# A change to a kernel

A Trainium2 kernel in Tile. Each change is traced through the code before it is run; then its result is given, and at the end why.

## The inputs

From the reference program:

~~~python
kernel_name = 'mk_gnn_ffn_d4_gnn_r16_ae2ca6'
~~~

The reference program's inputs, by name, type and shape:

~~~text
x: float32 [3125, 256]
src: int32 [100000]
dst: int32 [100000]
edge_attr_2: float32 [100000, 2]
edge_attr_3: float32 [100000, 3]
edge_weight: float32 [100000]
L0_gnn_W: float32 [256, 256]
L0_gnn_b: float32 [256]
L0_gnn_W1: float32 [256, 256]
L0_gnn_b1: float32 [256]
L0_gnn_W2: float32 [256, 256]
L0_gnn_b2: float32 [256]
L0_ffn_router_w: float32 [8, 256]
L0_ffn_w1: float32 [8, 256, 256]
L0_ffn_b1: float32 [8, 256]
L0_ffn_w2: float32 [8, 256, 256]
L0_ffn_b2: float32 [8, 256]
L1_gnn_W_forward: float32 [64, 256]
L1_gnn_W_reverse: float32 [64, 256]
L1_gnn_attn_forward: float32 [1, 4, 64]
L1_ffn_Wr: float32 [256, 8]
L1_ffn_br: float32 [8]
L1_ffn_ln_g: float32 [8, 256]
L1_ffn_ln_b: float32 [8, 256]
L1_ffn_W1: float32 [8, 256, 1024]
L1_ffn_b1: float32 [8, 1024]
L1_ffn_W2: float32 [8, 1024, 256]
L1_ffn_b2: float32 [8, 256]
L2_gnn_W: float32 [256, 256]
L2_gnn_a_src: float32 [8, 32]
L2_gnn_a_dst: float32 [8, 32]
L2_gnn_edge_W: float32 [256, 3]
L2_gnn_edge_b: float32 [256]
L2_gnn_bias: float32 [256]
L2_ffn_Wg: float32 [8, 256]
L2_ffn_bg: float32 [8]
L2_ffn_W1: float32 [8, 1024, 256]
L2_ffn_b1: float32 [8, 1024]
L2_ffn_W2: float32 [8, 256, 1024]
L2_ffn_b2: float32 [8, 256]
L3_gnn_W: float32 [3, 256, 256]
L3_gnn_b: float32 [3, 256]
L3_ffn_gate_w: float32 [256, 8]
L3_ffn_gate_b: float32 [8]
L3_ffn_w1: float32 [8, 256, 1024]
L3_ffn_b1: float32 [8, 1024]
L3_ffn_w2: float32 [8, 1024, 256]
L3_ffn_b2: float32 [8, 256]
~~~

## The kernel

This version passes the check below. Parts that the changes do not touch are left out, as marked.

~~~python
import math
from contextlib import ExitStack, contextmanager
import concourse.bass as bass
import concourse.tile as tile
from concourse import mybir
from concourse._compat import with_exitstack
from concourse.bass import ds
from concourse import bass_isa
F32 = mybir.dt.float32
BF16 = mybir.dt.bfloat16
I32 = mybir.dt.int32
AF = mybir.ActivationFunctionType
# ... lines 13 to 19 left out
P = 128
# ... lines 21 to 24 left out
NE = 8
# ... lines 26 to 28 left out
CH = 4
G = CH * P
NU = (E + NT * (G - 1)) // G
NCK = NU * CH
SB = 8
NB = (NU + SB - 1) // SB
NUP = NB * SB
NBLK = NT * NT
NKB = (E // P + NBLK + NT * (CH - 1)) // CH * CH
# ... lines 38 to 42 left out
USUAL_NKB = 1104
# ... lines 44 to 54 left out
class Net:
# ... lines 56 to 73 left out
        self.before = const.tile([P, P], F32, name="before")
        nc.vector.tensor_scalar(self.before, jmp, 0.0, None, op0=OP.is_gt)
# ... lines 76 to 101 left out
    def layernorm(self, src, dst):
# ... lines 103 to 108 left out
        for t0 in range(0, NT, 5):
# ... lines 110 to 114 left out
            if dst is not None:
# ... lines 116 to 118 left out
    def copy(self, k, out, in_):
        if k % 2:
            self.nc.vector.tensor_copy(out, in_)
        else:
            self.nc.scalar.copy(out, in_)
    def transposed(self, src, dst, psum, n=NT):
        nc = self.nc
        for t in range(n):
# ... lines 127 to 129 left out
            self.copy(t, dst[:, :, t * P : (t + 1) * P], ps)
# ... lines 131 to 138 left out
    def one_hots(self, pool, name, out, of, n, bufs=2):
# ... lines 140 to 149 left out
    def in_order(self, *engines):
        traced = self.nc.cur_bb.bb.instructions
        before = traced[-1] if len(traced) else None
        yield
        start = next((i + 1 for i in reversed(range(len(traced))) if traced[i] is before), 0)
# ... lines 155 to 164 left out
    def load_regs(self, engine, of, u, n, after, most=NT - 1):
# ... lines 166 to 168 left out
        if after is not None:
# ... lines 170 to 172 left out
    def load_reg(self, engine, u, after, of=None, most=NT - 1):
        return self.load_regs(engine, self.tid if of is None else of, u, 1, after, most)[0]
# ... lines 175 to 178 left out
    def sort_edges(self):
        nc, tc, a = self.nc, self.tc, self.a
        with tc.tile_pool(name="sg", bufs=1) as keep:
            with ExitStack() as st:
                early = st.enter_context(tc.tile_pool(name="sr", bufs=1))
                with tc.tile_pool(name="sd", bufs=1) as pool, \
                        tc.tile_pool(name="sd_ps", bufs=1, space=PSUM) as psum:
# ... lines 186 to 193 left out
                    with tc.tile_pool(name="st", bufs=1) as gpool:
# ... lines 195 to 197 left out
                with tc.tile_pool(name="dg", bufs=1) as pool, \
                        tc.tile_pool(name="dg_ps", bufs=1, space=PSUM) as psum:
# ... lines 200 to 203 left out
    def table_of_edges(self, dst_i):
        nc, tc, a = self.nc, self.tc, self.a
        self.table_d = self.dram.tile([E + G, 8], F32, name="sorted_d")
        with tc.tile_pool(name="te", bufs=1) as pool:
            pay = pool.tile([EP, EC, 8], F32, name="pay_d")
            at = pool.tile([EP, EC, 3], F32, name="at")
            nc.sync.dma_start(out=at, in_=a["edge_attr_3"])
            nc.scalar.copy(pay[:, :, 0:3], at)
            at2 = pool.tile([EP, EC, 2], F32, name="at2")
            nc.sync.dma_start(out=at2, in_=a["edge_attr_2"])
            nc.scalar.copy(pay[:, :, 6:8], at2)
# ... lines 215 to 240 left out
    def sort_by_dst(self):
# ... lines 242 to 244 left out
        with tc.tile_pool(name="rx", bufs=1) as pool, tc.tile_pool(name="rx_ps", bufs=1, space=PSUM) as psum:
            one = pool.tile([EP, EC], F32, name="rx_one")
            nc.vector.memset(one, 1.0)
            for i in range(3):
# ... lines 249 to 259 left out
                for b in range(B):
# ... lines 261 to 264 left out
                    nc.scalar.copy(cnt[:, b : b + 1], cs[:, EC - 1 : EC])
# ... lines 266 to 383 left out
    def edge_rows(self, pool):
# ... lines 385 to 393 left out
        NH = NUP // 2
# ... lines 395 to 399 left out
        pen = pool.tile([NH, 2, G + 4], F32, name="tb_m", bufs=2)
        nc.vector.memset(pen, 0.0)
        nc.vector.tensor_tensor(pen[:, :, : G + 1], co[:, :, : G + 1], co[:, :, 1:], op=OP.is_equal)
        nc.vector.tensor_tensor(pen[:, :, G + 1 : G + 3], co[:, :, 0:2], co[:, :, G:], op=OP.is_equal)
        nc.vector.tensor_scalar(pen, pen, 1.0, BIG, op0=OP.subtract, op1=OP.mult)
        for i in range(2):
            nc.sync.dma_start(out=self.pens[i * NH : (i + 1) * NH], in_=pen[:, i])
# ... lines 407 to 409 left out
    def rows_of_edges(self, pool, psum):
# ... lines 411 to 414 left out
        for src, dst, n in ((er[:, :NCK], self.lo_rows, NCK), (er[:, NCK:], self.att_rows, NCK * 9)):
            for c0 in range(0, n, P):
# ... lines 417 to 420 left out
                self.copy(i, row[:m], pt[:m])
# ... lines 422 to 424 left out
    def ranks(self, keep, pool):
# ... lines 426 to 439 left out
        nc.scalar.copy(pay[:, :, 0], lo)
        nc.scalar.copy(pay[:, :, 1], self.lo_d)
        nc.scalar.copy(pay[:, :, 2], self.w_g)
        nc.scalar.copy(pay[:, :, 3:5], raw[:, :, 6:8])
        table = self.dram.tile([P * NKB, 5], F32, name="chunks")
        part = NKB // 20
        blank = pool.tile([P, part, 5], F32, name="tb_blank")
        nc.vector.memset(blank[:, :, 0:2], -1.0)
        nc.vector.memset(blank[:, :, 2:5], 0.0)
        for q in range(20):
            nc.scalar.dma_start(
                out=table.rearrange("(p c) w -> p c w", p=P)[:, q * part : (q + 1) * part, :], in_=blank)
        with tc.tile_pool(name="tb_ps", bufs=1, space=PSUM) as psum:
# ... lines 453 to 571 left out
    def degrees(self, pool, psum):
# ... lines 573 to 579 left out
        nc.scalar.copy(numbers, self.iota)
# ... lines 581 to 591 left out
        for c0 in range(0, NCK, JB):
# ... lines 593 to 599 left out
            nc.scalar.copy(oh[:, :, 0, :], eq)
# ... lines 601 to 631 left out
    def blocks(self):
# ... lines 633 to 635 left out
        with tc.tile_pool(name="bk", bufs=1) as pool, tc.tile_pool(name="bo", bufs=4) as op, \
                tc.tile_pool(name="bk_ps", bufs=4, space=PSUM) as psum:
# ... lines 638 to 649 left out
            for h in range(4):
                k0, k1 = h * N2, min((h + 1) * N2, NKB)
                pb = psum.tile([P, N2], F32, name="bk_ps", bufs=1)
                for q in range(BQ):
                    ge = op.tile([BP, N2], F32, name="bk_ge", bufs=2)
                    nc.vector.tensor_scalar(ge[:, : k1 - k0], ki[:BP, k0:k1], f[:, q : q + 1], None, op0=OP.is_ge)
                    nc.tensor.matmul(pb[:, : k1 - k0], self.ones[:BP], ge[:, : k1 - k0], start=q == 0, stop=q == BQ - 1)
                ge = op.tile([NT, N2], F32, name="bk_get", bufs=2)
                nc.vector.tensor_scalar(ge[:, : k1 - k0], ki[:NT, k0:k1], f1, None, op0=OP.is_ge)
                pl = psum.tile([1, N2], F32, name="bk_pl", bufs=1)
                nc.tensor.matmul(pl[:, : k1 - k0], self.ones[:NT, 0:1], ge[:, : k1 - k0], start=True, stop=True)
                nc.vector.tensor_scalar(til[:, k0:k1], pl[:, : k1 - k0], 1.0, None, op0=OP.subtract)
                end = op.tile([P, N2], F32, name="bk_end", bufs=2)
                nc.vector.tensor_scalar(end[:, : k1 - k0], ki[:, k0:k1], self.n_chunks, 1.0,
                                        op0=OP.is_ge, op1=OP.subtract)
                nc.vector.tensor_tensor(bid[:, 1 + k0 : 1 + k1], pb[:, : k1 - k0], end[:, : k1 - k0], op=OP.add)
# ... lines 666 to 672 left out
            self.tiles = self.dram.tile([1, NKB + NKB // CH], I32, name="tiles")
# ... lines 674 to 679 left out
            nc.scalar.copy(numbers, self.iota)
# ... lines 681 to 683 left out
            def build(k0, k1):
                last.clear()
                ch = op.tile([P, 240, 5], F32, name="ch", bufs=2)
                o = nc.sync.dma_start(out=ch[:, : k1 - k0, :],
                                      in_=self.chunks.rearrange("(p c) w -> p c w", p=P)[:, k0:k1, :])
# ... lines 689 to 692 left out
                def nodes(k):
                    n = min(4, k1 - k)
# ... lines 695 to 704 left out
                for k in range(k0, k1):
                    c = (k - k0) % 4
                    if c == 0:
                        if k + 4 < k1:
# ... lines 709 to 715 left out
                    new = carry if k == k1 - 1 else op.tile([P, 2, P], F32, name="bk_acc", bufs=40)
# ... lines 717 to 724 left out
            def whole(k0, k1):
                for _ in build(k0, k1):
# ... lines 727 to 749 left out
            with ExitStack() as more:
                for k0, k1 in TAILS:
                    more.enter_context(tc.If(n > k0))
                    whole(k0, k1)
    def first_layer(self):
        nc, tc, a = self.nc, self.tc, self.a
        self.xw = self.dram.tile([P, NT, D], F32, name="xw")
        with tc.tile_pool(name="l0x", bufs=2) as xp, tc.tile_pool(name="l0xps", bufs=2, space=PSUM) as psum:
# ... lines 758 to 760 left out
            for t in range(NT):
# ... lines 762 to 767 left out
                self.copy(t, xT, ps)
# ... lines 769 to 772 left out
                self.copy(t + 1, y, py)
                nc.sync.dma_start(out=self.xw[:, t, :], in_=y)
    def gcn(self):
        nc, tc, a = self.nc, self.tc, self.a
        with ExitStack() as st:
# ... lines 778 to 791 left out
            with tc.tile_pool(name="l0h", bufs=1) as hp, \
                    tc.tile_pool(name="l0hps", bufs=2, space=PSUM) as psum:
# ... lines 794 to 796 left out
                for t in range(NT):
# ... lines 798 to 800 left out
                    pa = psum.tile([P, D], F32, name="ps_a")
# ... lines 802 to 828 left out
    def logits(self, pool, psum, xT, rw, bias):
# ... lines 830 to 838 left out
        if bias is None:
# ... lines 840 to 896 left out
    def slots(self, pool, keep, psum, oh1, oh2):
# ... lines 898 to 903 left out
        pc = psum.tile([P, NT, NE], F32, name="ps_c", bufs=1)
        nc.tensor.matmul(pc.rearrange("p t e -> p (t e)"), self.upto, bf, start=True, stop=True)
# ... lines 906 to 923 left out
        nc.vector.tensor_tensor(row, run.rearrange("p e t -> p t e"), pc, op=OP.add)
# ... lines 925 to 927 left out
        slot = pool.tile([P, 2, NT], F32, name="sl_s")
# ... lines 929 to 993 left out
    def experts(self, eid, tok, to, xrows, ybuf, pre, b, F, act, usual, scale_shift=None, gated=False):
# ... lines 995 to 998 left out
        with ExitStack() as st:
# ... lines 1000 to 1006 left out
            def group(u):
# ... lines 1008 to 1016 left out
                if scale_shift is not None:
# ... lines 1018 to 1026 left out
                for k in range(2):
# ... lines 1028 to 1030 left out
                    if scale_shift is None:
                        self.copy(k, xe[:, k, :], pt)
# ... lines 1033 to 1083 left out
    def moe(self, layer):
        nc, tc, a = self.nc, self.tc, self.a
        with ExitStack() as st:
            xp = st.enter_context(tc.tile_pool(name="ex", bufs=1, side="right"))
            xrows, ybuf = self.xrows[layer], self.ybuf[layer]
            with tc.tile_pool(name="exn", bufs=1) as np_, \
                    tc.tile_pool(name="exps", bufs=2, space=PSUM) as psum:
# ... lines 1091 to 1116 left out
            with tc.tile_pool(name="ey", bufs=2, side="right") as yp:
# ... lines 1118 to 1126 left out
    def attention(self):
        nc, tc, a = self.nc, self.tc, self.a
        O, H = 64, 4
# ... lines 1130 to 1133 left out
        QS = 4
        with ExitStack() as st:
# ... lines 1136 to 1142 left out
            with tc.tile_pool(name="l1x", bufs=1) as xp, \
                    tc.tile_pool(name="l1t", bufs=4) as tp, \
                    tc.tile_pool(name="l1xps", bufs=2, space=PSUM) as psum:
                ch = xp.tile([P, NKB, 5], F32, name="ch")
                nc.sync.dma_start(out=ch, in_=self.chunks.rearrange("(p c) w -> p c w", p=P))
                for k0 in range(0, NKB, P):
# ... lines 1149 to 1152 left out
                    nc.scalar.copy(row[:n], pt[:n])
                    nc.scalar.dma_start(out=rows[k0 : k0 + n], in_=row[:n])
                nc.scalar.copy(lo, ch[:, :, 1])
                nc.scalar.copy(ab, ch[:, :, 3:5])
# ... lines 1157 to 1160 left out
                at = xp.tile([O, H], F32, name="at")
# ... lines 1162 to 1173 left out
                for t in range(NT):
# ... lines 1175 to 1178 left out
                    self.copy(t, table[:, t, :], ps)
            late = st.enter_context(tc.tile_pool(name="l1e", bufs=1))
            ex = late.tile([P, NKB, H], F32, name="ex")
# ... lines 1182 to 1185 left out
            def settle(k0, k1, i):
                e = ex[:, k0:k1, :]
                nc.vector.scalar_tensor_tensor(e, e, 0.2, e, op0=OP.mult, op1=OP.max)
                no = late.tile([P, NKB - USUAL_NKB], F32, name="none")
                nc.vector.tensor_scalar(no[:, : k1 - k0], lo[:, k0:k1], 0.0, -BIG, op0=OP.is_lt, op1=OP.mult)
                nc.vector.tensor_tensor(e, e, no[:, : k1 - k0, None].to_broadcast([P, k1 - k0, H]), op=OP.add)
                nc.vector.tensor_reduce(top[:, i, :], e.rearrange("p c h -> p h c"), AX.X, OP.max)
            with tc.tile_pool(name="l1g", bufs=6) as gp, tc.tile_pool(name="l1m", bufs=4) as mp, \
                    tc.tile_pool(name="l1gps", bufs=4, space=PSUM) as psum:
                def messages(q0, q1, parts):
                    done = {}
                    for i, (k0, k1) in parts.items():
                        done[k1 // CH - 1] = (k0, k1, i)
                    ohs, gs, regs, last = {}, {}, {}, {}
                    for q in range(q0, q1 + 2):
# ... lines 1201 to 1215 left out
                        if q0 <= q - 2 < q1:
# ... lines 1217 to 1224 left out
                            nc.scalar.copy(ex[:, k : k + CH, :], m[:, :, O:])
                            nc.sync.dma_start(out=stash[q - 2], in_=m)
                            if q - 2 in done:
                                settle(*done[q - 2])
                part = USUAL_NKB // QS
                messages(0, USUAL_NKB // CH, {i: (i * part, (i + 1) * part) for i in range(QS)})
# ... lines 1231 to 1238 left out
            def exps(k0, k1):
                for h in range(H):
                    nc.scalar.activation(ex[:, k0:k1, h], ex[:, k0:k1, h], AF.Exp, bias=best[:, h : h + 1])
            flat = acc.rearrange("p t d -> p (t d)")
            with tc.tile_pool(name="l1s", bufs=4) as sp, tc.tile_pool(name="l1w", bufs=1) as wp, \
                    tc.tile_pool(name="l1ps", bufs=4, space=PSUM) as psum:
# ... lines 1245 to 1247 left out
                def sums(q0, q1):
                    adds, pss = [], {}
                    for q in range(q0, q1 + 2):
                        k = q * CH
                        if q < q1:
# ... lines 1253 to 1266 left out
                            nc.vector.tensor_tensor(
                                rhs[:, :, : H * O].rearrange("p c (h f) -> p c h f", h=H),
                                m[:, :, None, :O].to_broadcast([P, CH, H, O]),
                                ex[:, k : k + CH, :, None].to_broadcast([P, CH, H, O]), op=OP.mult)
                            nc.scalar.copy(rhs[:, :, H * O : H * O + H], ex[:, k : k + CH, :])
                            ps = psum.tile([P, AW], F32, name="ps_a")
# ... lines 1273 to 1295 left out
    def gat_constants(self, pool, psum):
        nc = self.nc
        H, R = 8, P
        pi = pool.tile([P, 1], I32, name="c_pi")
        nc.gpsimd.iota(pi, pattern=[[0, 1]], base=0, channel_multiplier=1)
        ji = pool.tile([P, R], I32, name="c_ji")
        nc.gpsimd.iota(ji, pattern=[[1, R]], base=0, channel_multiplier=0)
        def column(name, op, v):
            t = pool.tile([P, 1], I32, name=f"c_{name}i")
            nc.vector.tensor_scalar(t, pi, v, None, op0=op)
# ... lines 1306 to 1311 left out
        nc.vector.tensor_scalar(i4, pi, 3, 3, op0=OP.arith_shift_right, op1=OP.bitwise_and)
        i4f = pool.tile([P, 1], F32, name="c_i4f")
        nc.vector.tensor_copy(i4f, i4)
        of = pool.tile([P, 1], F32, name="c_of")
        nc.vector.scalar_tensor_tensor(of, i4f, 4.0, p32, op0=OP.mult, op1=OP.add)
        self.heads = pool.tile([P, 2, 56], F32, name="c_heads")
        nc.vector.memset(self.heads, 0.0)
        for k in range(2):
            q = pool.tile([P, 1], F32, name="c_q", bufs=2)
            nc.vector.tensor_scalar(q, p32, 4.0 * k, None, op0=OP.add)
            nc.vector.tensor_scalar(self.heads[:, k, 24:32], self.iota[:, :H], q, None, op0=OP.is_equal)
        self.of_group = pool.tile([R, SB], F32, name="c_of_group")
        nc.vector.tensor_scalar(self.of_group, self.iota[:, :SB], of, None, op0=OP.is_equal)
        self.of_head = pool.tile([R, H], F32, name="c_of_head")
        nc.vector.tensor_scalar(self.of_head, self.iota[:R, :H], pm8[:R], None, op0=OP.is_equal)
        pt = psum.tile([H, R], F32, name="c_pt")
        nc.tensor.transpose(pt, self.of_head, self.ident[:R, :R])
        self.to_rows = pool.tile([H, R], F32, name="c_to_rows")
        nc.vector.tensor_copy(self.to_rows, pt)
    def gat(self):
        nc, tc, a = self.nc, self.tc, self.a
        H, C = 8, 32
        HC = C + 1
        HW = H * HC
        TW = HW + H
        R = P
        SP = mybir.EngineType.SP
        self.tid = self.tid_d
        idx, lo = self.idx_d, self.lo_d
        table = self.dram.tile([NT * P, TW], F32, name="table2")
        rows = self.dram.tile([NT * P, 3, D], BF16, name="rows2")
        kept = self.dram.tile([P, NT, D], F32, name="kept")
        with ExitStack() as st:
            keep = st.enter_context(tc.tile_pool(name="l2", bufs=1))
            we = keep.tile([27, D], BF16, name="we_rest")
            we_f = keep.tile([3, D], F32, name="we_f")
            nc.sync.dma_start(out=we_f, in_=a["L2_gnn_edge_W_T"])
            we_p = keep.tile([3, 3, D], BF16, name="we_p")
            self.split(keep, we_f, [we_p[:, i, :] for i in range(3)], "we_rest")
            for i in range(3):
                for j in range(3):
                    nc.sync.dma_start(out=we[9 * i + 3 * j : 9 * i + 3 * j + 3], in_=we_p[:, i, :])
            col = keep.tile([P, 2, 2], F32, name="col")
            with nc.allow_non_contiguous_dma("two small columns"):
                nc.sync.dma_start(out=col[:, 0, :], in_=a["L2_gnn_edge_b"].rearrange("(k p) -> p k", p=P))
                nc.sync.dma_start(out=col[:, 1, :],
                                  in_=a["L2_gnn_a_dst"].rearrange("h f -> (h f)").rearrange("(k p) -> p k", p=P))
            bias = keep.tile([P, D], F32, name="bias")
            nc.sync.dma_start(out=bias, in_=row_bcast(a["L2_gnn_bias"], D))
            with tc.tile_pool(name="l2x", bufs=1) as xp, \
                    tc.tile_pool(name="l2t", bufs=3) as tp, \
                    tc.tile_pool(name="l2xps", bufs=2, space=PSUM) as psum:
                self.gat_constants(keep, psum)
                w = xp.tile([P, 2, D], F32, name="w")
                nc.sync.dma_start(out=w, in_=a["L2_gnn_W_T"].rearrange("(k p) f -> p k f", p=P))
                av = xp.tile([P, D], F32, name="av")
                nc.sync.dma_start(out=av, in_=row_bcast(a["L2_gnn_a_src"], D))
                xn = xp.tile([P, NT, D], F32, name="xn")
                self.layernorm(self.x, xn)
                xT = xp.tile([P, 2, NT * P], F32, name="xT")
                self.transposed(xn, xT, psum)
                for t in range(NT):
                    ps = psum.tile([P, D], F32, name="ps_y")
                    for k in range(2):
                        nc.tensor.matmul(ps, xT[:, k, t * P : (t + 1) * P], w[:, k, :],
                                         start=k == 0, stop=k == 1)
                    ts = tp.tile([P, TW], F32, name="ts")
                    tv = ts[:, :HW].rearrange("p (h f) -> p h f", h=H)
                    hr = tp.tile([P, 3, D], BF16, name="hr")
                    self.split(tp, ps, [hr[:, i, :] for i in range(3)], "hr_rest")
                    nc.sync.dma_start(out=rows[t * P : (t + 1) * P], in_=hr)
                    nc.scalar.copy(tv[:, :, :C], ps.rearrange("p (h f) -> p h f", h=H))
                    nc.vector.memset(tv[:, :, C : C + 1], 1.0)
                    pr = tp.tile([P, D], F32, name="pr")
                    nc.vector.tensor_tensor(pr, av, ps, op=OP.mult)
                    nc.vector.tensor_reduce(ts[:, HW:], pr.rearrange("p (h f) -> p h f", h=H), AX.X, OP.add)
                    nc.sync.dma_start(out=table[t * P : (t + 1) * P, :], in_=ts)
            nc.vector.tensor_tensor(self.x, self.x, bias[:, None, :].to_broadcast([P, NT, D]), op=OP.add)
            nc.scalar.dma_start(out=kept, in_=self.x)
            acc = keep.tile([P, NT * HW], F32, name="acc2")
            nc.vector.memset(acc, 0.0)
            with tc.tile_pool(name="l2g", bufs=1) as gp, tc.tile_pool(name="l2i", bufs=3) as ip, \
                    tc.tile_pool(name="l2o", bufs=2) as op, tc.tile_pool(name="l2b", bufs=1) as bp, \
                    tc.tile_pool(name="l2ps", bufs=1, space=PSUM) as psum:
                LAG = 2 * SB
                gs, ins, ots, tts, asbs, pals, ersk, wts, pos = {}, {}, {}, {}, {}, {}, {}, {}, {}
# ... lines 1398 to 1403 stand in the diff
                    bufs.append(x[:, i * CH * TW : (i + 1) * CH * TW].rearrange("p (c w) -> p c w", c=CH))
                numbers = psum.tile([P, P], F32, name="l2_iota")
                nc.scalar.copy(numbers, self.iota)
                asb2 = [bp.tile([P, CH, R], F32, name=f"asb{i}") for i in range(2)]
                pen2 = [bp.tile([R, G + 4], F32, name=f"pen{i}") for i in range(2)]
                for t in asb2 + pen2:
                    nc.gpsimd.memset(t, 0.0)
                def row_of(i):
                    return 32 * (i % 4) + 8 * (i // 4)
                def load(k):
                    g = bufs[k % len(bufs)]
                    for c in range(CH):
                        self.gather(g[:, c, :], table, idx[:, k * CH + c : k * CH + c + 1])
                    gs[k] = g
                    r = self.load_reg(SP, k, lasts[-4] if len(lasts) >= 4 else None)
                    hd = ip.tile([P, 3, D], BF16, name="hd")
                    lasts.append(nc.sync.dma_start(
                        out=hd, in_=rows.rearrange("(t p) i d -> t p i d", p=P)[ds(r, 1)].rearrange(
                            "o p i d -> p (o i) d")))
                    lb = ip.tile([P, G], BF16, name="lb")
                    nc.sync.dma_start(out=lb, in_=row_bcast(self.lo_rows, G, k * G))
                    at = ip.tile([27, G], BF16, name="at")
                    nc.sync.dma_start(out=at, in_=bass.AP(
                        tensor=self.att_rows.tensor, offset=self.att_rows.offset + k * 9 * G,
                        ap=[[0, 3], [G, 9], [1, G]]))
                    ins[k] = hd, lb, at
                def mask(k):
                    ot = op.tile([P, G], BF16, name="ot")
                    nc.vector.tensor_scalar(ot, ins[k][1], self.pidx, None, op0=OP.is_equal)
                    ots[k] = ot
                    if k % SB == 0:
                        first = bp.tile([H, 1], F32, name="first", bufs=3)
                        nc.scalar.copy(first, ins[k][1][:H, 0:1])
                        LO0[k // SB] = first
                def encode(k):
                    at = ins[k][2]
                    ersk[k] = []
                    for h in range(2):
                        er = op.tile([P, G], F32, name="er", bufs=4)
                        ersk[k].append(er)
                        pe = psum.tile([P, G], F32, name="ps_e", bufs=2)
                        nc.tensor.matmul(pe, we[:, h * P : (h + 1) * P], at, start=True, stop=True)
                        nc.scalar.activation(er, pe, AF.Relu, bias=col[:, 0, h : h + 1])
                def product(k):
                    hd, ers = ins[k][0], ersk[k]
                    tt = op.tile([P, 2, G], F32, name="tt", bufs=5)
                    for h in range(2):
                        ph = psum.tile([P, G], F32, name="ps_hd", bufs=2)
                        for i in range(3):
                            nc.tensor.matmul(ph, hd[:, i, h * P : (h + 1) * P], ots[k], start=i == 0, stop=i == 2)
                        nc.vector.scalar_tensor_tensor(tt[:, h, :], ers[h], col[:, 1, h : h + 1], ph,
                                                       op0=OP.add, op1=OP.mult)
                    tts[k] = tt
                def source(k):
                    b, i = divmod(k, SB)
                    if i == 0:
                        asbs[b] = asb2[b % 2]
                    r = row_of(i)
                    nc.scalar.copy(asbs[b][:, :, r : r + H], gs[k][:, :, HW:])
                def score(k):
                    b, i = divmod(k, SB)
                    if i == 0:
                        pals[b] = psum.tile([R, G], F32, name="ps_al")
                    if i % 4 < 3 and k < NU - 1:
                        return
                    j, ks = i // 4, range(k - i % 4, k + 1)
                    for h in range(2):
                        for q, kk in enumerate(ks):
                            nc.tensor.matmul(
                                pals[b][32 * q : 32 * q + 32].rearrange("r (p c) -> r c p", c=CH),
                                self.heads[:, h, 24 - 8 * j : 56 - 8 * j],
                                tts[kk][:, h, :].rearrange("q (c p) -> q c p", c=CH),
                                start=j == 0 and h == 0, stop=False)
                def pens(b):
                    for i in range(SB):
                        nc.scalar.dma_start(
                            out=pen2[b % 2][row_of(i) : row_of(i) + H],
                            in_=bass.AP(tensor=self.pens.tensor,
                                        offset=self.pens.offset + (b * SB + i) * (G + 4), ap=[[0, H], [1, G + 4]]))
                def scores(b):
                    pal = pals[b]
                    for c in range(CH):
                        nc.tensor.matmul(pal[:, c::CH], asbs[b][:, c, :], self.ident, start=False, stop=c == CH - 1)
                    al = bp.tile([R, G], F32, name="al", bufs=2)
                    nc.scalar.copy(al, pal)
                    part[b] = al, pen2[b % 2]
                def leaky(b):
                    al, pen = part[b]
                    nc.vector.scalar_tensor_tensor(al, al, 0.2, al, op0=OP.mult, op1=OP.max)
                    vals = bp.tile([R, 4], F32, name="vals")
                    nc.vector.tensor_copy(vals[:, 0:2], pen[:, G + 1 : G + 3])
                    part[b] = al, pen, vals
                def forth(b):
                    al, pen, vals = part[b]
                    sf = bp.tile([R, G], F32, name="sf", bufs=2)
                    nc.vector.tensor_tensor_scan(sf, pen[:, :G], al, -BIG, OP.add, OP.max)
                    nc.vector.tensor_copy(vals[:, 2:3], sf[:, G - 1 :])
                    sfs[b] = sf
                def behind(b):
                    al, pen, vals = part[b]
                    sf = sfs[b]
                    nc.vector.tensor_tensor_scan(sf[:, ::-1], pen[:, G:0:-1], al[:, ::-1], -BIG, OP.add, OP.max)
                    nc.vector.tensor_copy(vals[:, 3:4], sf[:, 0:1])
                    spread = bp.tile([R, 4, SB], F32, name="spread")
                    nc.vector.tensor_tensor(spread, self.of_group[:, None, :].to_broadcast([R, 4, SB]),
                                            vals[:, :, None].to_broadcast([R, 4, SB]), op=OP.mult)
# ... lines 1510 to 1516 stand in the diff
                    u = bp.tile([H, 2 * SB + 2], F32, name="u", bufs=3)
                    if b == 0:
                        nc.vector.memset(u[:, 0:1], -BIG)
                    else:
                        nc.vector.tensor_copy(u[:, 0:1], U[b - 1][:, SB : SB + 1])
                    nc.vector.tensor_tensor_scan(u[:, 1 : SB + 1], ch[:, 0], ch[:, 2], u[:, 0:1], OP.add, OP.max)
                    nc.vector.memset(u[:, 2 * SB + 1 :], -BIG)
                    nc.vector.tensor_tensor_scan(u[:, 2 * SB : SB : -1], ch[:, 1, ::-1], ch[:, 3, ::-1],
                                                 -BIG, OP.add, OP.max)
# ... lines 1526 to 1544 stand in the diff
                    sf = sfs[b]
                    nc.vector.tensor_tensor_scan(sf[:, ::-1], pen[:, G:0:-1], sf[:, ::-1], ini[:, 1:2], OP.add, OP.max)
                def shifted(b):
                    al, sf = part[b][0], sfs[b]
                    nc.vector.tensor_tensor(al, al, sf, op=OP.subtract)
                    if b > 0:
                        d = bp.tile([H, 2], F32, name="d")
                        nc.vector.tensor_tensor(d[:, 0:1], U[b][:, 0:1], sf[:H, 0:1], op=OP.subtract)
                        nc.vector.tensor_scalar(d[:, 0:1], d[:, 0:1], 0.0, None, op0=OP.min)
                        SC[b] = d
                def exps(b):
                    al = part[b][0]
                    nc.scalar.activation(al, al, AF.Exp)
                    if b > 0:
# ... lines 1559 to 1570 stand in the diff
                        same = bp.tile([H, 1], F32, name="same")
                        nc.vector.tensor_scalar(same, pen[:H, 0:1], 0.0, None, op0=OP.is_equal)
                        nc.vector.scalar_tensor_tensor(d[:, 0:1], d[:, 1:2], 1.0, same, op0=OP.subtract, op1=OP.mult)
                        f = bp.tile([H, H], F32, name="f")
                        nc.vector.tensor_scalar(f, self.ident[:H, :H], d[:, 0:1], None, op0=OP.mult)
                        oh0 = bp.tile([H, P], F32, name="oh0")
                        nc.vector.tensor_scalar(oh0, self.iota[:H], LO0[b], None, op0=OP.is_equal)
                        SC[b] = oh0, f
# ... lines 1579 to 1585 stand in the diff
                        SC[b] = sc
                def weighted(k):
                    b, i = divmod(k, SB)
                    oh = op.tile([P, CH, P], F32, name="oh")
                    nc.vector.tensor_tensor(oh, numbers[:, None, :].to_broadcast([P, CH, P]),
                                            lo[:, k * CH : (k + 1) * CH, None].to_broadcast([P, CH, P]),
                                            op=OP.is_equal)
                    wt = op.tile([P, CH, HW], F32, name="wt")
                    nc.vector.tensor_tensor(wt.rearrange("p c (h f) -> p c h f", h=H),
                                            gs[k][:, :, :HW].rearrange("p c (h f) -> p c h f", h=H),
                                            EX[b][:, :, row_of(i) : row_of(i) + H, None].to_broadcast([P, CH, H, HC]),
                                            op=OP.mult)
# ... lines 1598 to 1604 stand in the diff
                def added(k):
                    b, i = divmod(k, SB)
                    po = pos[k]
                    rv = self.load_reg(DVE, k, adds[-4] if len(adds) >= 4 else None)
                    sl = acc[:, ds(rv * HW, HW)]
                    if i == 0 and b > 0:
                        slv = sl.rearrange("p (h f) -> p h f", h=H)
# ... lines 1612 to 1618 stand in the diff
                    mask(k0)
                    encode(k0)
                    nxt = k0
                    for k in range(k0, k1 + LAG + 3):
                        ago = [done.get(k - i) for i in range(9)]
                        def step(i, *fs):
                            if ago[i] is not None:
                                for f in fs:
                                    f(ago[i])
                        if k + 1 < k1:
                            load(k + 1)
                        if k % SB == 3 and k < k1:
                            pens(k // SB)
                        if k + 1 < k1:
                            encode(k + 1)
                        step(7, exps)
                        if k0 <= k - LAG - 2 < k1:
                            added(k - LAG - 2)
                        if k < k1:
                            product(k)
                        while nxt < min(k if k in done else k - 2, k1):
                            source(nxt)
                            nxt += 1
# ... lines 1642 to 1648 stand in the diff
                        step(3, back)
                        if k + 1 < k1:
# ... lines 1651 to 1659 stand in the diff
                        step(7, factors)
                        step(8, rescales)
                with self.in_order(PE, DVE, ACT):
                    run(0, 26 * SB)
                n = nc.values_load(self.n_groups[0:1, 0:1], min_val=0, max_val=NU)
                with tc.If(n > 26 * SB):
                    with self.in_order(PE, DVE, ACT):
                        run(26 * SB, NU)
            for t in range(0, NT, 5):
                nc.sync.dma_start(out=self.x[:, t : t + 5, :], in_=kept[:, t : t + 5, :])
            rec = self.small.tile([P, NT * H], F32, name="l2_rec")
            accv = acc.rearrange("p (n f) -> p n f", f=HC)
            nc.vector.tensor_scalar(rec, accv[:, :, C], 1e-10, None, op0=OP.max)
            nc.vector.reciprocal(rec, rec)
            for t in range(NT):
                av = accv[:, t * H : (t + 1) * H, :C]
                nc.vector.tensor_tensor(av, av, rec[:, t * H : (t + 1) * H, None].to_broadcast([P, H, C]),
                                        op=OP.mult)
                xv = self.x[:, t, :].rearrange("p (h f) -> p h f", h=H)
                nc.vector.tensor_tensor(xv, xv, av, op=OP.add)
    def hops(self):
        nc, tc = self.nc, self.tc
        n = nc.values_load(self.most_out[0:1, 0:1], min_val=0, max_val=E)
        with tc.If(n > 256) as c:
            self.hops_with(False)
        with c.Else():
            self.hops_with(True)
    def hops_with(self, parts):
        nc, tc, a = self.nc, self.tc, self.a
        with ExitStack() as st:
            keep = st.enter_context(tc.tile_pool(name="l3", bufs=1))
            gp = st.enter_context(tc.tile_pool(name="l3g", bufs=3))
            op = st.enter_context(tc.tile_pool(name="l3o", bufs=3))
            psum = st.enter_context(tc.tile_pool(name="l3ps", bufs=2, space=PSUM))
            w = keep.tile([P, 3, 2, D], F32, name="w")
            nc.sync.dma_start(out=w, in_=a["L3_gnn_W"].rearrange("i (k p) f -> p i k f", p=P))
            b = keep.tile([P, 3, D], F32, name="b")
            nc.sync.dma_start(out=b.rearrange("p i d -> p (i d)"), in_=row_bcast(a["L3_gnn_b"], 3 * D))
            def rows():
                if parts:
                    return keep.tile([P, NT, 3, D], BF16, name="h", bufs=2)
                return keep.tile([P, NT, D], F32, name="h", bufs=2)
            def put(h, t, src, *args, **kw):
                if not parts:
                    nc.vector.tensor_scalar(h[:, t, :], src, *args, **kw)
                    return
                f = op.tile([P, D], F32, name="hf")
                nc.vector.tensor_scalar(f, src, *args, **kw)
                self.split(op, f, [h[:, t, i, :] for i in range(3)], "h_rest")
            h = rows()
            norm = self.layernorm(self.x, None)
            for t in range(NT):
                f = op.tile([P, D], F32, name="hn")
                norm(t, f)
                put(h, t, f, self.out_norm[:, t : t + 1], None, op0=OP.mult)
            for i in range(3):
                new = rows() if i < 2 else None
                state = {}
                def load(t):
                    m = gp.tile([P, NT, P], F32, name="m")
                    nc.sync.dma_start(
                        out=m, in_=self.mats[:NBLK].rearrange("(i j) p m n -> i m p j n", j=NT)[t, 0])
                    if not parts:
                        return m, psum.tile([P, D], F32, name="ps_a")
                    mb = gp.tile([P, NT, P], BF16, name="mb", bufs=2)
                    nc.scalar.copy(mb, m)
                    return mb, psum.tile([P, 2, D], F32, name="ps_a")
                def multiply(m, pa, js):
                    for j in js:
                        if parts:
                            nc.tensor.matmul(pa.rearrange("p i d -> p (i d)"), m[:, j, :],
                                             h[:, j, 0:2, :].rearrange("p i d -> p (i d)"),
                                             start=j == 0, stop=False)
                            nc.tensor.matmul(pa[:, 1, :], m[:, j, :], h[:, j, 2, :],
                                             start=False, stop=j == NT - 1)
                        else:
                            nc.tensor.matmul(pa, m[:, j, :], h[:, j, :], start=j == 0, stop=j == NT - 1)
                def scaled(t, pa):
                    acc = op.tile([P, D], F32, name="acc")
                    scale = self.in_norm[:, t : t + 1]
# ... lines 1740 to 1745 left out
                def turned(t):
# ... lines 1747 to 1751 left out
                    nc.scalar.copy(aT, pt)
# ... lines 1753 to 1764 left out
                for t in range(NT):
                    m, pa = load(t)
                    multiply(m, pa, range(9))
                    if t > 0:
                        turned(t - 1)
# ... lines 1770 to 1774 left out
                turned(NT - 1)
                finished(NT - 1)
                h = new
    def switch(self):
        nc, tc, a = self.nc, self.tc, self.a
        with ExitStack() as st:
            xp = st.enter_context(tc.tile_pool(name="s", bufs=1))
            self.finite_constants(xp)
            with tc.tile_pool(name="sx", bufs=1) as np_, \
                    tc.tile_pool(name="sxps", bufs=2, space=PSUM) as psum:
# ... lines 1785 to 1797 left out
                pc = psum.tile([P, NT, NE], F32, name="ps_c", bufs=1)
                nc.tensor.matmul(pc.rearrange("p t e -> p (t e)"), self.upto, ohf, start=True, stop=True)
# ... lines 1800 to 1822 left out
                nc.vector.tensor_tensor(pos8, run.rearrange("p e t -> p t e"), pc, op=OP.add)
# ... lines 1824 to 1829 left out
                of = np_.tile([P, NT, NE], F32, name="of")
# ... lines 1831 to 1843 left out
            with tc.tile_pool(name="sy", bufs=2) as yp:
# ... lines 1845 to 1893 left out
    same = ["L0_gnn_W", "L0_gnn_W1", "L0_gnn_W2", "L0_gnn_b2", "L0_ffn_w1", "L0_ffn_w2", "L0_ffn_b2",
            "L1_gnn_W_forward", "L1_gnn_W_reverse", "L1_ffn_Wr", "L1_ffn_br", "L1_ffn_W1", "L1_ffn_W2",
            "L1_ffn_b2", "L2_gnn_edge_b", "L2_gnn_bias", "L2_ffn_bg", "L2_ffn_b2", "L3_gnn_W", "L3_gnn_b",
            "L3_ffn_gate_w", "L3_ffn_gate_b", "L3_ffn_w1", "L3_ffn_w2", "L3_ffn_b2", "L2_gnn_a_src",
            "L2_gnn_a_dst"]
# ... lines 1899 to 1929 left out
~~~

## The check

Each version is built for the chip and then run in the instruction-level simulator with its race detector on. The run must end, and the outputs must be finite and agree with the reference within bounds. A version can fail by a data race, a semaphore race, a deadlock, NaN or inf, wrong values, a read of memory that it has not written, or a refusal by the build. The simulator fills memory that was never written with NaN and refuses most reads of bytes that still belong to an earlier tile. Tile gives a tile its slot at its first write; tiles of one tag take their slots in the order in which the code first writes them, while other ready work may be reordered; a deadlock over slots is found when the kernel is built.

## Change 1, to the kernel above

~~~diff
--- before.py
+++ after.py
@@ -1398,6 +1398,9 @@
                 M, EX, U, CONT, SC, LO0 = {}, {}, {}, {}, {}, {}
                 adds, lasts = [], []
                 part, sfs = {}, {}
+                now = [None]
+                XA, XB, XC = HW, HW + 4 * SB, HW + 6 * SB
+                XW = XC + H
                 x = self.x.rearrange("p t d -> p (t d)")
                 bufs = [gp.tile([P, CH, TW], F32, name=f"g{i}") for i in range(14)]
                 for i in range(NT * D // (CH * TW)):
@@ -1510,7 +1513,7 @@
                     part[b] = al, pen, spread
                 def across(b):
                     al, pen, spread = part[b]
-                    pc = psum.tile([H, 4 * SB], F32, name="ps_x")
+                    pc = now[0][:H, XA:XB]
                     nc.tensor.matmul(pc, self.of_head, spread.rearrange("r v g -> r (v g)"), start=True, stop=True)
                     ch = bp.tile([H, 4, SB], F32, name="ch")
                     nc.vector.tensor_copy(ch.rearrange("h v g -> h (v g)"), pc)
@@ -1526,19 +1529,21 @@
                     U[b] = u
                 def back(b):
                     al, pen, _ = part[b]
-                    pi = psum.tile([R, 2, SB], F32, name="ps_x")
+                    pi = now[0][:, XB:XC].rearrange("p (i g) -> p i g", i=2)
                     nc.tensor.matmul(pi[:, 0, :], self.to_rows, U[b][:, :SB], start=True, stop=True)
                     nc.tensor.matmul(pi[:, 1, :], self.to_rows, U[b][:, SB + 2 :], start=True, stop=True)
                     part[b] = al, pen, pi
-                def whole_forth(b):
+                def own(b):
                     al, pen, pi = part[b]
                     sel = bp.tile([R, 2, SB], F32, name="sel")
                     nc.vector.tensor_tensor(sel, pi, self.of_group[:, None, :].to_broadcast([R, 2, SB]), op=OP.mult)
                     ini = bp.tile([R, 2], F32, name="ini", bufs=2)
                     nc.vector.tensor_reduce(ini, sel, AX.X, OP.add)
+                    part[b] = al, pen, ini
+                def whole_forth(b):
+                    al, pen, ini = part[b]
                     sf = bp.tile([R, G], F32, name="sf", bufs=2)
                     nc.vector.tensor_tensor_scan(sf, pen[:, :G], al, ini[:, 0:1], OP.add, OP.max)
-                    part[b] = al, pen, ini
                     sfs[b] = sf
                 def whole_back(b):
                     al, pen, ini = part[b]
@@ -1559,12 +1564,10 @@
                         nc.scalar.activation(SC[b][:, 1:2], SC[b][:, 0:1], AF.Exp)
                 def turned(b):
                     al = part[b][0]
-                    px = psum.tile([P, CH, R], F32, name="ps_x")
+                    px = psum.tile([P, CH, R], F32, name="ps_ex")
                     for c in range(CH):
                         nc.tensor.transpose(px[:, c, :], al[:, c::CH], self.ident[:R, :R])
-                    ex = bp.tile([P, CH, R], F32, name="ex", bufs=2)
-                    nc.scalar.copy(ex, px)
-                    EX[b] = ex
+                    EX[b] = px
                 def factors(b):
                     if b > 0:
                         pen, d = part[b][1], SC[b]
@@ -1579,7 +1582,7 @@
                 def rescales(b):
                     if b > 0:
                         oh0, f = SC[b]
-                        pr = psum.tile([P, H], F32, name="ps_x")
+                        pr = now[0][:, XC:XW]
                         nc.tensor.matmul(pr, oh0, f, start=True, stop=True)
                         sc = bp.tile([P, H], F32, name="sc")
                         nc.vector.tensor_scalar(sc, pr, 1.0, None, op0=OP.add)
@@ -1598,7 +1601,7 @@
                     wts[k] = oh, wt
                 def summed(k):
                     oh, wt = wts[k]
-                    po = psum.tile([P, HW], F32, name="ps_a")
+                    po = now[0][:, :HW]
                     for c in range(CH):
                         nc.tensor.matmul(po, oh[:, c, :], wt[:, c, :], start=c == 0, stop=c == CH - 1)
                     pos[k] = po
@@ -1612,7 +1615,7 @@
                         nc.vector.tensor_tensor(slv, slv, SC[b][:, :, None].to_broadcast([P, H, HC]), op=OP.mult)
                     adds.append(nc.vector.tensor_tensor(sl, sl, po, op=OP.add))
                 def run(k0, k1):
-                    done = {min((b + 1) * SB, k1): b for b in range(k0 // SB, (k1 + SB - 1) // SB)}
+                    done = {(b + 1) * SB: b for b in range(k0 // SB, (k1 + SB - 1) // SB)}
                     adds.clear()
                     lasts.clear()
                     load(k0)
@@ -1642,7 +1645,8 @@
                         if k0 < k <= k1:
                             score(k - 1)
                         step(0, scores)
-                        step(7, turned)
+                        if k >= k0 + LAG + 1 or ago[3] is not None or ago[8] is not None:
+                            now[0] = psum.tile([P, XW], F32, name="ps_a")
                         step(3, across)
                         if k0 <= k - LAG - 1 < k1:
                             summed(k - LAG - 1)
@@ -1651,9 +1655,11 @@
                             mask(k + 1)
                         if k0 <= k - LAG < k1:
                             weighted(k - LAG)
+                        step(7, turned)
                         step(0, leaky)
                         step(1, forth)
                         step(2, behind)
+                        step(3, own)
                         step(4, whole_forth)
                         step(5, whole_back)
                         step(6, shifted)
~~~

### Trace

1. The hunks in order.
   - Hunk 1 adds `now = [None]` and the column offsets `XA, XB, XC, XW`.
   - `across`: `pc` becomes a slice of `now[0]` instead of its own `ps_x` tile.
   - `back`: `pi` becomes a slice of `now[0]`. `own` is split out of `whole_forth` and holds the `sel`/`ini` reduction.
   - `turned`: the tag goes from `ps_x` to `ps_ex`. The SBUF copy `ex` is removed and `EX[b] = px` stays in PSUM.
   - `rescales`: `pr` becomes a slice of `now[0]`.
   - `summed`: `po` becomes `now[0][:, :HW]`.
   - `run`: the keys of `done` lose their `min(..., k1)`.
   - Loop: a `ps_a` tile of `[P, XW]` is made under a condition, and `turned` moves below `weighted`.
   - Loop: `step(3, own)` is added.

2. Offsets and banks. HW = 8*33 = 264, so XA = 264, XB = 264+32 = 296, XC = 264+48 = 312 and XW = 320. `pc` takes 32 columns = 4*SB, `pi` takes 16 = 2*SB, and `pr` takes 8 = H. The tile is 1280 bytes, inside one 2 KiB bank. Banks before: `l2_iota` 1, `ps_e` 2, `ps_hd` 2, `ps_al` 1, `ps_x` 1, `ps_a` 1, total 8. After: `ps_ex` replaces `ps_x`, total 8. The `px` tile is 4*128*4 = 2048 bytes, exactly one bank. SBUF only loses `ex`. The space closes.

3. Does a start flag in the shared bank destroy a neighbour? The Trainium skill's PSUM page says that a first matmul clears written-bits over the whole bank for its quadrants, not the data. The order in one iteration is `pc` (start and stop), the four `po` matmuls, two `pi` matmuls with start, and possibly `pr` with start. The run is under `self.in_order(PE, DVE, ACT)`. The `po` group is a contiguous loop `for c in range(CH)`, so no other start falls inside it. After stop, cleared bits do not alter `po`, which is only read afterwards. `pc` sets bits only in its own columns, and `po` at c=0 clears them anyway. No sum is lost.

4. Can DVE read one part while PE writes another part of the bank? `nc.vector.tensor_copy(ch..., pc)` precedes the `po` matmuls in the code. The four slices belong to one tile, and Tile orders same-bank accesses of two engines within a tensor. So `po` waits for the `ch` copy, `own`'s read of `pi` follows both `pi` matmuls, and `added` reads `po` after `pr`. No collision follows, only waiting.

5. First trips with k0=0, LAG=16. `done` = {8:0, 16:1, ...}. At k=8 `scores(0)`; at k=11 `ago[3]` is 0, a tile is made, `across(0)` writes `pc`, `back(0)` writes `pi`, and `own(0)` reads it. At k=12 no tile is made, and `whole_forth(0)` reads `ini`, not `pi`. At k=15 `exps(0)` and `turned(0)`. At k=16 `ago[8]` is 0, so a tile is made, but `rescales(0)` skips on `b > 0`, so it is never written. `weighted(0)` reads `EX[0]`, set at k=15. At k=17 a tile is made and `summed(0)` writes it; at k=18 `added(0)` reads `pos[0]` before the next tile.

6. Does the unwritten tile of k=16 harm anything? A slot is given at first write, so it takes none, and nobody reads it. The same holds at k1+17 and k1+18, where `summed` has ended and `ago[8]` may be None. The last `summed(k1-1)` runs at k1+16 and `added(k1-1)` at k1+17, above that iteration's tile call. No waiter arises from these tiles under the slot rule.

7. Can the single `ps_a` slot deadlock? A new tile's first write comes at `across`, `summed` or, as at k=224 of the second run, `rescales` in iteration k. The old tile's readers are the `ch` copy, `own`, `sc` in `rescales` (all in iteration k-1 or earlier) and `added(k - LAG - 2)`, which is traced above the tile call in iteration k. Every release therefore precedes the new write in the order enforced on PE and DVE. Middle trip k=43: `added(25)` reads the tile of k=42, then `across(4)` opens the new one, `summed(26)` follows and `back(4)` follows that. `back` waits for `U[4]`, which DVE computes from `ch` after `pc`; none of that waits for `back`. No cycle.

8. Can the single `ps_ex` slot deadlock? `turned(b)` runs at k = 8b+15. `weighted` for block b's units 8b..8b+7 runs at k = 8b+16..8b+23. `turned(b+1)` is at k = 8b+23, and the same iteration traces `weighted(8b+7)` first, because `step(7, turned)` now stands below it. So all readers of `px` of block b precede the first transpose of block b+1. With the old position above `weighted`, the first transpose would have had to wait for a reader traced after it; the moved line avoids this.

9. A last block that is partial: would it break that spacing? With the old `min((b + 1) * SB, k1)` a short block would reach `turned` early, ahead of `weighted` for the earlier block. The new key `(b + 1) * SB` keeps 8 iterations between blocks. The largest key is at most k1+7, so step 8 falls at k1+15 at the latest, below the end k1+LAG+3 = k1+19. `score(k1-1)` runs at k = k1, at or before `scores`. In `source`, `min(..., k1)` still caps `nxt`, and by the later key all sources up to k1 are done. `pens` has its own condition, unaffected. `added(8b)` runs at 8b+18 and `rescales(b)` at 8b+16, so the factor is ready.

10. Second run, k0=208 and block 26. `across(26)` is at k=219. `rescales(26)` is at k=224, which is below k0+LAG+1 = 225, but `ago[8]` is not None and the tile is made. It reads `oh0, f` written by `factors(26)` at 223. So `now[0]` is never stale for `pr`.

11. Is the new EX operand legal? The second input of `wt` is a PSUM view with fp32, strides R, 1 and a broadcast 0; the first is `gs[k]` in SBUF. The skill's PSUM page allows one PSUM tensor input for VectorE. The other DVE reads pair PSUM with SBUF too: `sel` takes `pi` with `self.of_group`, and `sl` takes `acc` with `po`. `numbers` in the one-hot is paired with SBUF `lo`. `pc` sits at partitions 0..7, a legal start. GpSimd touches none of these.

12. The tuple in `part[b]`: `behind` leaves `spread` third, `across` reads it, `back` stores `pi`, `own` reads `pi` and stores `ini`, and `whole_forth` and `whole_back` read `ini`. `own` follows `back` in the same iteration. `ini` has 2 buffers, with one block per 8 iterations. All writes precede reads under the right name.

13. Does `al` survive the later transpose? `al` has bufs=2; `al` of block b+2 is made at k = 8b+24, after `turned(b)` at 8b+15. `exps` at step 7 stands earlier in the same iteration than `turned`. The transposes read the exponentials.

14. Weighing. No fault was found. The riskiest access is `weighted` reading `EX[b]` from the single PSUM slot `ps_ex`, closed by `step(7, turned)` placed after `weighted(k - LAG)` together with the unclipped `done` keys. The next is `po` sharing a bank with three other results, closed by the contiguous group and Tile's bank ordering. A small risk remains in tiles made and never written. The forecast is a pass.

Verdict before the run: it passes the check (chance of passing: 87 in 100).

### Result

The version passed the check. It also gave the right result on a Trainium2 chip.

## Why change 1 passed

A near version deadlocked:

~~~text
DeadlockException: Deadlock detected!
Tile ps_ex_83997 (needed by I-83998, InstMatmult from kernel.py::1569) is waiting for a slot of tag 'ps_ex' (without tag= or offset=, a tile's tag is its name) of pool 'l2ps' (bufs=1); all of that tag's slots are held by ps_ex_83928.
If the tiles on a line above must be live at the same time, raise bufs= for their tag or give some of them another tag.
  line 1932, in kernel: with _tile.TileContext(nc) as tc:
~~~

From that version to this one:

~~~diff
--- before.py
+++ after.py
@@ -1616,5 +1616,5 @@
                     adds.append(nc.vector.tensor_tensor(sl, sl, po, op=OP.add))
                 def run(k0, k1):
-                    done = {min((b + 1) * SB, k1): b for b in range(k0 // SB, (k1 + SB - 1) // SB)}
+                    done = {(b + 1) * SB: b for b in range(k0 // SB, (k1 + SB - 1) // SB)}
                     adds.clear()
                     lasts.clear()
~~~

The easiest place to break is the single `ps_ex` slot. `EX[b] = px` stays in PSUM, so the slot is free only after the last `weighted` of block b has read it. For full blocks, `turned(b+1)` comes at k = 8b+23, the iteration of `weighted(8b+7)`, and `step(7, turned)` stands below `weighted(k - LAG)`.

For a short last block this version uses `done = {(b + 1) * SB: b ...}`. The near version clipped that key to `k1`. With r < 8 units in block b, `turned(b)` came at 8b+r+7, before `weighted(8b-1)` at 8b+15. The clip changes a key only if `k1` is no multiple of 8. 26*SB = 208 is one, so it follows that NU is not and that the second `run` was affected.

The message fits: `ps_ex_83997`, wanted by the matmult I-83998, waits for `ps_ex_83928`. It names no blocks; likely they are the short last block and the one before, with `weighted` held behind PE work traced after the transposes.

The deciding rule, that a one-buffer slot's readers must not be held behind work that the enforced order puts after the next tile's first write, comes from the code and the message. The near version was refused while building, so nothing of it reached a chip. The passing version also gave the right result on a chip.

The trace in hindsight. Steps 8 and 9 decided it: step 8 gave the full-block spacing, and step 9 named the clipped key as sending a short block to `turned` "ahead of `weighted` for the earlier block". Recounted, 8b+15, 8b+23, k1+7, k1+15 and k1+19 hold, as do 1280 bytes, eight banks and iterations 43, 219, 223 and 224. Steps 3 and 7 rest partly on the ordering by `in_order`, most of whose body is left out. Step 8's remark on the old position of `turned` was not tested, since both versions shown have the moved line. The result settles the doubt about tiles made and never written, and that about the single `ps_a` slot, so far as this build shows.

To carry over. When a result is left in a one-buffer PSUM tile in place of an SBUF copy and the order on the engines is enforced, check that every reader of the old tile is traced before the first write of the next, for a short last block too.
